# A change to a kernel

A Trainium2 kernel in raw Bass. Each change is traced through the code before it is run; then its result is given, and at the end why.

## The inputs

From the reference program:

~~~python
kernel_name = 'mk_metaformer_d2_conv_nchw96_09e4d5'
~~~

The reference program's inputs, by name, type and shape:

~~~text
x: float32 [2, 96, 256, 256]
L0_conv_qkv_w: float32 [288, 96]
L0_conv_qkv_b: float32 [288]
L0_conv_proj_w: float32 [96, 96]
L0_conv_proj_b: float32 [96]
L0_conv_rel_height: float32 [23, 16]
L0_conv_rel_width: float32 [23, 16]
L0_ffn_W1: float32 [384, 96]
L0_ffn_b1: float32 [384]
L0_ffn_W2: float32 [96, 384]
L0_ffn_b2: float32 [96]
L1_conv_f_w: float32 [96, 96]
L1_conv_f_b: float32 [96]
L1_conv_v_w: float32 [96, 96]
L1_conv_v_b: float32 [96]
L1_conv_proj_w: float32 [96, 96]
L1_conv_proj_b: float32 [96]
L1_conv_sim_alpha: float32 [1]
L1_conv_sim_beta: float32 [1]
L1_ffn_W1: float32 [384, 96]
L1_ffn_b1: float32 [384]
L1_ffn_W2: float32 [96, 384]
L1_ffn_b2: float32 [96]
~~~

## The kernel

This version passes the check below. Parts that the changes do not touch are left out, as marked.

~~~python
from collections import namedtuple
from contextlib import ExitStack
import numpy as np
import concourse.bass as bass
from concourse import mybir
ALU = mybir.AluOpType
ACT = mybir.ActivationFunctionType
AX = mybir.AxisListType
F32 = mybir.dt.float32
I32 = mybir.dt.int32
F16 = mybir.dt.float16
F8 = mybir.dt.float8e5
BATCH, C, SIDE = 2, 96, 256
# ... lines 14 to 21 left out
STRIPS = QS_ // WS
# ... lines 23 to 33 left out
TILES = NW // 2
HID = 4 * C
NK = HID // 128
E1, M1 = 4, 4
DC = C // E1
EM = E1 * M1
# ... lines 40 to 44 left out
N = QUADS * STRIPS
LAG_B = STRIPS + 2
LAG_C = 2 * STRIPS + 2
# ... lines 48 to 51 left out
        self.sem, self.count, self.lag = sem, count, lag
    def at(self, step, k):
        return step * self.count + (k + 1 - self.lag * self.count)
On = namedtuple("On", "ahead b1 b2 b c1 c2 c3 next_b next_c1 x2 reused")
def stage(n):
    return On(ahead=n + 1 < N, b1=n >= 1, b2=n >= 2, b=LAG_B <= n < LAG_B + N,
              c1=LAG_C <= n < LAG_C + N, c2=LAG_C < n <= LAG_C + N, c3=LAG_C + 1 < n <= LAG_C + N + 1,
              next_b=LAG_B <= n + 1 < LAG_B + N, next_c1=LAG_C <= n + 1 < LAG_C + N,
              x2=n + 2 < N, reused=n > LAG_B)
def build(nc, x, tok, consts, out, x2_kept, xn2_kept, sims_kept, top_xn, top_keys):
    with ExitStack() as ctx:
        def sb(name, shape, dt=F32):
            return ctx.enter_context(nc.sbuf_tensor(name, shape, dt))
        def signal(name, count, lag=0):
            return Signal(ctx.enter_context(nc.semaphore(name)), count, lag)
# ... lines 67 to 115 left out
        b2q = [sb(f"b2q{i}", [128, C], F16) for i in range(2)]
# ... lines 117 to 121 left out
        rs_b_chain = [sb(f"rn_{i}", [128, 32 + 12]) for i in range(4)]
        rs_x = sb("rs_x", [128, 12])
        rs_c_chain = [sb(f"rz_{i}", [128, TILES]) for i in range(4)]
        norm2 = sb("norm2", [128, 32])
        dots, cosines, sims, winners, ranks = (
            sb(name, [128, TILES * E1, M1]) for name in ("dots", "cosines", "sims", "winners", "ranks"))
# ... lines 128 to 130 left out
        mv_z = sb("mv_z", [128, TILES, 2])
# ... lines 132 to 135 left out
        y16c = sb("y16c", [128, 2, 4, C], F16)
# ... lines 137 to 146 left out
        headmask = sb("headmask", [C, E1, M1])
        order = sb("order", [128, TILES * E1, M1])
# ... lines 149 to 155 left out
        centre_b = sb("centre_b", [C, E1, M1])
        pooled_all = sb("pooled_all", [PROW, E1, M1])
        gathered = sb("gathered", [PROW, E1, M1])
# ... lines 159 to 162 left out
        agg = sb("agg", [C, E1, M1])
        mix_w = sb("mix_w", [128, 4, C])
        best = sb("best", [128, TILES * E1])
# ... lines 166 to 168 left out
        xc = [later[:, i * TILES * C:(i + 1) * TILES * C].rearrange("p (t c) -> p t c", c=C)
# ... lines 170 to 256 left out
        ft_flip = signal("ft_flip", 2, LAG_B)
        ft_ready = signal("ft_ready", 2, LAG_B)
        feat_ready = signal("feat_ready", 2, LAG_B)
        fsq_ready = signal("fsq_ready", 2, LAG_B)
        dots_ready = signal("dots_ready", 2, LAG_B)
        norm2_ready = signal("norm2_ready", 3, LAG_B)
        newton_n = signal("newton_n", 1, LAG_B)
        newton_d = signal("newton_d", 7, N - 1)
        cos_ready = signal("cos_ready", 1, LAG_B)
        exp_n_ready = signal("exp_n_ready", 1, LAG_B)
        best_step = signal("best_step", 7, LAG_B)
        simw_ready = signal("simw_ready", 1, LAG_B)
        simw_stored = semaphore("simw_stored")
        gather_ready = signal("gather_ready", 1, LAG_B)
        gather_added = signal("gather_added", 1, LAG_B)
        xc_loaded = semaphore("xc_loaded")
        simw_loaded = semaphore("simw_loaded")
        st_flip = signal("st_flip", 1, LAG_C)
        st_ready = signal("st_ready", 1, LAG_C)
# ... lines 276 to 282 stand in the diff
        zct_ready = signal("zct_ready", 2, LAG_C + 1)
        hc_ready = signal("hc_ready", 2 * NK, LAG_C + 1)
        hc_evac = signal("hc_evac", 2 * NK, LAG_C + 1)
        hc_biased = signal("hc_biased", 2 * NK, LAG_C + 1)
        hc_quant = signal("hc_quant", 2 * NK, LAG_C + 1)
        yc_ready = signal("yc_ready", 2, LAG_C + 2)
        yc_evac = signal("yc_evac", 2, LAG_C + 2)
        yc_biased = signal("yc_biased", 2, LAG_C + 2)
        xc_ready = signal("xc_ready", 2, LAG_C + 2)
        out_stored = semaphore("out_stored")
        centre_pe = signal("centre_pe", 3, 1)
        centre_dve = signal("centre_dve", 8, 1)
        newton_q = signal("newton_q", 8, 1)
        agg_pe = signal("agg_pe", 3, 2)
        agg_dve = signal("agg_dve", 5, 2)
        const_loaded = semaphore("const_loaded")
        layer1_loaded = semaphore("layer1_loaded")
        setup_dve = semaphore("setup_dve")
        gate = semaphore("gate")
# ... lines 302 to 308 left out
        def _(sp):
# ... lines 310 to 398 left out
            def store_sims(n):
                sp.wait_ge(simw_ready.sem, simw_ready.at(n, 1))
                sp.sem_inc(gate, 1)
                sp.dma_start(sims_kept[n - LAG_B, :, :], simw[:, :, :].rearrange("p t e -> p (t e)")
                             ).then_inc(simw_stored, 16)
            def load_b(n, par, reused):
# ... lines 405 to 407 left out
                sp.wait_ge(xn2_stored, (n - LAG_B) * 16 + 16)
                sp.sem_inc(gate, 1)
                sp.dma_start(xn2b[par].rearrange("p t c -> p (t c)"), xn2_kept[n - LAG_B, :, :]
# ... lines 411 to 418 left out
            def load_xc(n, par, reused):
# ... lines 420 to 424 left out
                sp.dma_start(xc[par].rearrange("p t c -> p (t c)"), x2_kept[n - LAG_C, :, :]
                             ).then_inc(xc_loaded, 16)
            def store_out(n, par):
                sp.wait_ge(xc_ready.sem, xc_ready.at(n, 2))
                sp.sem_inc(gate, 1)
                sp.dma_start(out[n - LAG_C - 2, :, :], xc[par].rearrange("p t c -> p (t c)")
                             ).then_inc(out_stored, 16)
            def strip(n, par, on, column=0):
# ... lines 433 to 437 left out
                if on.c3:
# ... lines 439 to 441 left out
                if on.c1:
                    load_xc(n, par, on.c3)
# ... lines 444 to 453 left out
            def drain(n, par, on):
                if on.c3:
                    store_out(n, par)
                if on.c1:
# ... lines 458 to 475 left out
            with sp.Fori(0, STRIPS - 1) as s:
                strip(s + 2, 0, stage(2))
            strip(LAG_B - 1, 1, stage(LAG_B - 1))
            for n in range(LAG_B, LAG_B + 2):
                strip(n, n % 2, stage(n))
            with sp.Fori(0, STRIPS // 2 - 3) as s:
                for par in range(2):
                    strip(2 * s + (LAG_B + 2 + par), par, stage(LAG_B + 2))
# ... lines 484 to 487 left out
            for j in range(2, STARTS + 1):
                first = max((j - 1) * COLUMN, LAG_C + 2)
                with sp.Fori(0, (j * COLUMN - 2 - first) // 2) as s:
# ... lines 491 to 500 left out
            with sp.Fori(0, STRIPS // 2) as s:
                for par in range(2):
                    drain(2 * s + (N + par), par, stage(N))
            for n in range(N + STRIPS, N + LAG_B):
                drain(n, n % 2, stage(n))
            with sp.Fori(0, STRIPS // 2 - 1) as s:
                for par in range(2):
                    drain(2 * s + (N + LAG_B + par), par, stage(N + LAG_B))
# ... lines 509 to 515 left out
        def _(pe):
# ... lines 517 to 538 left out
            def variance(n, c, on=None):
                if c == 0 and on and on.b:
                    pe.wait_ge(ft_ready.sem, ft_ready.at(n - 1, 2))
                elif c == 0 and on and on.b1:
# ... lines 543 to 549 left out
            def spread(n, c):
# ... lines 551 to 558 left out
                for j in range(4):
                    t = 4 * c + j
                    last = nc.tensor.transpose(work[spread_bank[c]][0:C, j * VT:(j + 1) * VT],
                                               rs_x[0:VT, t:t + 1].to_broadcast([VT, C]), ident[0:VT, 0:VT])
# ... lines 563 to 609 left out
            def attend(n, k, on):
# ... lines 611 to 629 left out
                def flip(p, e):
# ... lines 631 to 635 left out
                    if on.c3 and p == 1:
                        pe.wait_ge(yc_evac.sem, yc_evac.at(n, 1 + e))
# ... lines 638 to 641 left out
                    if on.c2 and p in (6, 7):
# ... lines 643 to 676 left out
                def flip_heads(b):
                    pe.wait_ge(heads_ready.sem, heads_ready.at(n, b + 1))
                    if b == 0:
# ... lines 680 to 685 left out
                        if on.c1:
# ... lines 687 to 705 left out
                for p in range(TILES):
                    if p + 1 < TILES:
                        scores(p + 1)
                    if p == 0:
                        if on.c3:
                            pe.wait_ge(hc_evac.sem, hc_evac.at(n - 1, 6))
                        if on.c2:
# ... lines 713 to 719 left out
                    if p == 2 and on.b:
                        for u in range(2):
# ... lines 722 to 724 left out
                            features(n, u)
                    if p == 3 and ahead:
                        variance(n + 1, 2, on)
                    if p == 4:
# ... lines 729 to 731 left out
                        if on.c2:
                            pe.wait_ge(zct_ready.sem, zct_ready.at(n, 2))
                        elif on.b:
                            pe.wait_ge(fsq_ready.sem, fsq_ready.at(n, 2))
                            pe.wait_ge(dots_ready.sem, dots_ready.at(n, 2))
# ... lines 737 to 753 left out
                    if p == 0:
                        if ahead:
                            mean(n + 1, 1)
                        if on.c3:
                            pe.wait_ge(exp_ready.sem, exp_ready.at(n, 2))
                            output_c(n, 0)
                            output_c(n, 1)
# ... lines 761 to 772 left out
                    if p == 3 and on.c2:
                        pe.wait_ge(fsq_ready.sem, fsq_ready.at(n, 2))
                        pe.wait_ge(dots_ready.sem, dots_ready.at(n, 2))
                        flip_zc(n, 0)
                        flip_zc(n, 1)
                    if p == 4 and on.c1:
                        if ahead:
                            pe.wait_ge(newton_x.sem, newton_x.at(n + 1, 1))
                        flip_sims(n, on)
# ... lines 782 to 798 left out
                    if on.c2 and p in (5, 6, 7):
                        pe.wait_ge(exp_ready.sem, exp_ready.at(n, 2 * p + 2))
                        hidden_c(n, 2 * p - 10)
                        hidden_c(n, 2 * p - 9)
# ... lines 803 to 807 left out
                if on.c1:
                    if on.c2:
# ... lines 810 to 816 left out
                if on.c1:
                    if on.c2:
# ... lines 819 to 869 left out
            def flip_features(n, u, par):
                if u == 0:
                    pe.wait_ge(b_loaded, (n - LAG_B) * 16 + 16)
# ... lines 873 to 878 left out
            def features(n, u):
                pe.wait_ge(ft_ready.sem, ft_ready.at(n, u + 1))
                for j in range(4):
                    last = mm(work[u][:, j * (C + EM):(j + 1) * (C + EM)], xn2_t[:, 4 * u + j, :],
                              wfa[:, :], start=True, stop=True)
                last.then_inc(feat_ready.sem, 1)
# ... lines 885 to 894 left out
            def flip_sims(n, on):
                pe.wait_ge(simw_loaded, (n - LAG_C) * 16 + 16)
                if on.b:
                    pe.wait_ge(ft_ready.sem, ft_ready.at(n, 2))
                for u in range(2):
                    last = nc.tensor.transpose(misc[:, u * 128:(u + 1) * 128],
                                               simw_c[:, 4 * u:4 * u + 4, :].rearrange("p t e -> p (t e)"),
                                               ident[:, :])
                last.then_inc(st_flip.sem, 1)
# ... lines 904 to 914 left out
            def hidden_c(n, i):
                u, k = i // NK, i % NK
                if k == 0:
                    pe.wait_ge(zct_ready.sem, zct_ready.at(n, u + 1))
                pe.wait_ge(hc_evac.sem, hc_evac.at(n, max(i - 1, 0)))
                pe.sem_inc(gate, 1)
                mm(hidden_bank[i % 2], w1q[1][:, k * 128:(k + 1) * 128], z8ct[:, u, :],
                   start=True, stop=True).then_inc(hc_ready.sem, 1)
            def output_c(n, u):
                pe.wait_ge(hc_quant.sem, hc_quant.at(n - 1, NK * (u + 1)))
                pe.sem_inc(gate, 1)
                for j in range(4):
                    for k in range(NK):
                        last = mm(fill[u][:, j * C:(j + 1) * C],
                                  h8c[:, k, u, j * 128:(j + 1) * 128], w2q[1][:, k, :],
                                  start=(k == 0), stop=(k == NK - 1))
                last.then_inc(yc_ready.sem, 1)
# ... lines 932 to 937 left out
                    flip_z(n, 1)
                    pe.wait_ge(zt_ready.sem, zt_ready.at(n, 2))
                    for i in range(2 * NK):
                        hidden(n, i)
                    output(n, 0)
                    output(n, 1)
                    pe.wait_ge(gather_added.sem, gather_added.at(n, 1))
                    pool(n - 1)
                    pool(n, SUMS + 2)
            def drain(n, k, on):
                if on.c3:
                    pe.wait_ge(hc_evac.sem, hc_evac.at(n, 0))
                    pe.wait_ge(y_evac.sem, y_evac.at(N, 0))
                    output_c(n, 0)
                    output_c(n, 1)
                if on.b:
                    pe.wait_ge(st_ready.sem, st_ready.at(n, 0))
# ... lines 955 to 980 stand in the diff
                    mix(n, 0, work)
                    mix(n, 1, work)
                if on.b:
                    gather(n, k % 2)
            def edge(r, n, centres, mixing, on):
                flat = gathered[:, :, :].rearrange("p e m -> p (e m)")
                if centres:
                    pe.wait_ge(centre_dve.sem, centre_dve.at(r, 1))
                if on.ahead:
                    pe.wait_ge(x1_ready.sem, x1_ready.at(n - 1, 2))
                    pe.wait_ge(q_stored.sem, q_stored.at(n, 6))
                else:
                    pe.wait_ge(st_ready.sem, st_ready.at(n, 0))
                    pe.wait_ge(mixed.sem, mixed.at(n, 0))
                if centres:
                    mm(misc[0:C, 0:M1], wft[:, :], pooled[:, :, :].rearrange("p a b -> p (a b)"),
                       start=True, stop=True).then_inc(centre_pe.sem, 1)
# ... lines 998 to 1047 left out
            with pe.Fori(3, 7) as r:
# ... lines 1049 to 1062 left out
        def _(act):
            run = nc.scalar.activation
            def setup():
                for sig in (squared, k_stored, v_stored, q_stored, exp_ready, heads_t_ready, zt_ready,
                            h_evac, h_quant, y_evac, ft_ready, fsq_ready, exp_n_ready, st_ready,
                            zct_ready, hc_evac, hc_quant, yc_evac):
# ... lines 1069 to 1074 left out
            def square(n, c):
                act.wait_ge(centred.sem, centred.at(n, c + 1))
                if c == 0:
# ... lines 1078 to 1080 left out
                    elif n > -2:
# ... lines 1082 to 1106 left out
            def attend(n, on):
# ... lines 1108 to 1114 left out
                for p in range(TILES):
# ... lines 1116 to 1140 left out
                    if p == 0:
                        if on.c3:
                            output_c(n, 0)
                            output_c(n, 1)
# ... lines 1145 to 1158 left out
                    if p == 3:
                        if on.c2:
                            store_zc(n, 0)
                            store_zc(n, 1)
# ... lines 1163 to 1167 left out
                    if p == 4:
# ... lines 1169 to 1171 left out
                        if on.c1:
# ... lines 1173 to 1179 left out
                    if on.c2 and p in (5, 6, 7):
                        hidden_c(n, 2 * p - 10)
                        hidden_c(n, 2 * p - 9)
                    if p == 6 and on.b:
                        similarity(n)
                    if on.c2 and p in (6, 7):
                        quantise_c(n, 2 * p - 12)
                        quantise_c(n, 2 * p - 11)
# ... lines 1188 to 1196 left out
                if on.c2:
                    quantise_c(n, 4)
                    quantise_c(n, 5)
# ... lines 1200 to 1235 left out
            def square_features(n, u):
                act.wait_ge(feat_ready.sem, feat_ready.at(n, u + 1))
                act.wait_ge(norm2_ready.sem, norm2_ready.at(n, 0))
                run(feat_sq[:, 4 * u:4 * u + 4, :],
                    work[u][:, 0:4 * (C + EM)].rearrange("p (t c) -> p t c", c=C + EM)[:, :, 0:C],
                    ACT.Square).then_inc(fsq_ready.sem, 1)
# ... lines 1242 to 1249 left out
            def store_zc(n, u):
                act.wait_ge(zct_flip.sem, zct_flip.at(n, u + 1))
                act.sem_inc(gate, 1)
                run(z8ct[:, u, :], work[u][0:C, :], ACT.Copy, saturate=False).then_inc(zct_ready.sem, 1)
            def hidden_c(n, i):
                act.wait_ge(hc_ready.sem, hc_ready.at(n, i + 1))
                act.wait_ge(hc_quant.sem, hc_quant.at(n, max(i - 3, 0)))
                run(h16c[:, i % 4, :], hidden_bank[i % 2], ACT.Copy).then_inc(hc_evac.sem, 1)
            def quantise_c(n, i):
                act.wait_ge(hc_biased.sem, hc_biased.at(n, i + 1))
                act.wait_ge(yc_ready.sem, yc_ready.at(n + 1, 0))
                act.sem_inc(gate, 1)
                run(h8c[:, i % NK, i // NK, :], h16c[:, i % 4, :], ACT.Copy, saturate=False
                    ).then_inc(hc_quant.sem, 1)
            def output_c(n, u):
                act.wait_ge(yc_ready.sem, yc_ready.at(n, u + 1))
                act.wait_ge(xc_ready.sem, xc_ready.at(n, 0))
                run(y16c[:, u, :, :], fill[u][:, 0:4 * C].rearrange("p (t c) -> p t c", c=C),
                    ACT.Copy).then_inc(yc_evac.sem, 1)
            def strip(n, on):
                attend(n, on)
                if not on.ahead:
                    ffn(n)
            def drain(n, on):
                if on.c3:
                    output_c(n, 0)
                    output_c(n, 1)
# ... lines 1277 to 1301 stand in the diff
                    square(n, c)
                for c in range(3):
                    store_keys(n, c)
            for i in range(6):
                store_queries(0, i)
            for n in range(2):
                strip(n, stage(n))
            with act.Fori(0, STRIPS) as s:
                strip(s + 2, stage(2))
            with act.Fori(0, STRIPS) as s:
                strip(s + LAG_B, stage(LAG_B))
            strip(LAG_C, stage(LAG_C))
            strip(LAG_C + 1, stage(LAG_C + 1))
            with act.Fori(0, N - 1 - (LAG_C + 2)) as s:
                strip(s + (LAG_C + 2), stage(LAG_C + 2))
            strip(N - 1, stage(N - 1))
            with act.Fori(0, LAG_B) as s:
                drain(s + N, stage(N))
            with act.Fori(0, LAG_C - LAG_B) as s:
                drain(s + (N + LAG_B), stage(N + LAG_B))
# ... lines 1322 to 1324 left out
        def _(dve):
            V = nc.vector
            def rsqrt_seed(chain, newton, parts, cols, at=0):
                v, y = (t[0:parts, at:at + cols] for t in (chain[0], chain[3]))
                V.tensor_scalar(y.bitcast(I32), v.bitcast(I32), -0.5, MAGIC, ALU.mult, ALU.add
                                ).then_inc(newton.sem, 1)
            def third_order(chain, step, parts, cols, newton, k, at=0):
# ... lines 1332 to 1337 left out
                V.scalar_tensor_tensor(a, b, -10.0 / 3.0, b, ALU.add, ALU.mult).then_inc(newton.sem, 1)
                dve.wait_ge(newton.sem, newton.at(step, k + 3))
                V.scalar_tensor_tensor(y, a, 5.0, y, ALU.add, ALU.mult).then_inc(newton.sem, 1)
            def second_order(chain, step, parts, cols, newton, k, finals, at=0):
# ... lines 1342 to 1347 left out
                for first, count, out_, done in finals:
                    V.scalar_tensor_tensor(out_, b[:, first:first + count], 1.5 * 0.375,
                                           y[:, first:first + count], ALU.add, ALU.mult
                                           ).then_inc(done.sem, 1)
            def rsqrt(chain, step, parts, cols, newton, base, finals, at=0):
                rsqrt_seed(chain, newton, parts, cols, at)
                third_order(chain, step, parts, cols, newton, base + 1, at)
                second_order(chain, step, parts, cols, newton, base + 5, finals, at)
            def cast_weights(layer):
# ... lines 1357 to 1362 left out
                V.tensor_copy(b2q[layer][:, :], b2e[:, :]).then_inc(setup_cast, 1)
                dve.wait_ge(setup_cast, 2 * layer + 2)
            def setup():
                for sig in (centred, newton_x, rstd_x, normed, max_ready, s_shifted, x1_ready,
                            sums_ready, heads_ready, ln1_bn, newton_c, ffn_bn, newton_f, rstd_f,
                            z_ready, h_biased, y_biased, x2_ready, dots_ready, norm2_ready, newton_n,
                            newton_d, cos_ready, best_step, simw_ready, gather_added, mixed, c_bn, newton_z, rstd_z, zc_ready,
                            hc_biased, yc_biased, xc_ready, centre_dve, newton_q, agg_dve):
# ... lines 1371 to 1377 left out
                for t in rs_b_chain:
# ... lines 1379 to 1385 left out
                V.tensor_copy(vrest[:, :, :, DH], vmask[:, None, :].to_broadcast([C, NW, NH]))
# ... lines 1387 to 1390 left out
            def centre_x(n, c):
                if c == 0:
                    if not isinstance(n, int) or n > 0:
                        dve.wait_ge(halo_ready.sem, halo_ready.at(n, 1))
                    elif n > -2:
# ... lines 1396 to 1401 left out
            def variance(n):
                dve.wait_ge(var_ready.sem, var_ready.at(n, 3))
                V.tensor_scalar(rs_b_chain[0][0:VT, 32:44], misc[0:VT, 0:12], 1e-6, None, ALU.add
# ... lines 1405 to 1410 left out
            def attend(n, on, par, slot):
                ahead, b1 = on.ahead, on.b1
                def normalise(b):
# ... lines 1414 to 1422 left out
                    V.tensor_tensor(heads_out[:, :, :, :].rearrange("p t i d -> p (t i) d"),
                                    groups[:, :, 0:DH],
                                    sums_inv[:, :, None].to_broadcast([128, 4 * NH, DH]), ALU.mult
                                    ).then_inc(heads_ready.sem, 1)
                def residual(b):
                    dve.wait_ge(proj_ready.sem, proj_ready.at(n, b + 1))
                    dve.wait_ge(res_loaded, n * 16 + 16)
                    V.tensor_tensor(x1[:, 4 * b:4 * b + 4, :], x_tok[:, 4 * b:4 * b + 4, :],
                                    misc[:, 0:4 * C].rearrange("p (t c) -> p t c", c=C), ALU.add
                                    ).then_inc(x1_ready.sem, 1)
                for p in range(TILES):
# ... lines 1434 to 1439 left out
                    V.tensor_tensor(shifted_r[:, p % 2, :, :].rearrange("p (e g) k -> p e g k", e=2),
                                    sc[:, :, :, MAIN:NKEY],
                                    maxes[:, p % 2, :, :, None].to_broadcast([128, 2, NG, REST]),
                                    ALU.subtract)
                    V.tensor_tensor(shifted[:, p % 2, :, :].rearrange("p (e g) k -> p e g k", e=2),
                                    sc[:, :, :, 0:MAIN],
                                    maxes[:, p % 2, :, :, None].to_broadcast([128, 2, NG, MAIN]),
                                    ALU.subtract).then_inc(s_shifted.sem, 1)
                    if p == 0:
                        if on.c2:
# ... lines 1450 to 1456 left out
                    if p == 1 and b1:
                        ffn_normalise(n - 1, 1, False, on.c2)
# ... lines 1459 to 1463 left out
                    if p == 2 and on.c3:
                        output_c(n, 0, par)
                        output_c(n, 1, par)
                    if p == 3:
# ... lines 1468 to 1470 left out
                        if on.c2:
                            normalise_c(n, 1 - par)
# ... lines 1473 to 1476 left out
                    if ahead and p == 4:
# ... lines 1478 to 1484 left out
                        rsqrt_seed(rs_b_chain, newton_x, parts, cols, at)
                        third_order(rs_b_chain, n + 1, parts, cols, newton_x, 2, at)
                    if p == 5:
                        if ahead:
                            at, parts, cols = (0, 128, 44) if on.b else (32, VT, 12)
                            finals = [(32 - at, 12, rs_x[0:parts, :], rstd_x)]
                            if on.b:
                                finals += [(0, 32, rs_b_chain[3][:, 0:32], newton_n)]
                            second_order(rs_b_chain, n + 1, parts, cols, newton_x, 6, finals, at)
                        elif on.b:
                            lone_root(n)
                        if on.b:
                            cosine(n)
# ... lines 1498 to 1505 left out
                    if p == 7:
# ... lines 1507 to 1509 left out
                        if on.c2:
                            hidden_c(n, 0)
                            hidden_c(n, 1)
# ... lines 1513 to 1515 left out
                        if on.c2:
                            hidden_c(n, 2)
                            hidden_c(n, 3)
# ... lines 1519 to 1526 left out
                if on.c2:
                    hidden_c(n, 4)
                    hidden_c(n, 5)
                if on.c1:
                    mix(n, 0, par, fill)
                if on.b:
                    best_of(n)
                if on.c1:
# ... lines 1535 to 1548 left out
            def ffn_normalise(n, u, with_stream, with_c=False):
                at, cols, base = (4 + TILES) * u, 4, 8 * u
                if with_c:
                    dve.wait_ge(c_bn.sem, c_bn.at(n + 1, 2))
                    V.tensor_scalar(rs_v[:, at + 4:at + 4 + TILES], mv_z[:, :, 1], 1e-5, None, ALU.add)
                dve.wait_ge(ffn_bn.sem, ffn_bn.at(n, 2 * u + 2))
                V.tensor_scalar(rs_v[:, at:at + 4], mv[:, 4 * u:4 * u + 4, 1], 1e-5, None, ALU.add
# ... lines 1556 to 1561 left out
                if with_c:
                    cols = 4 + TILES
                    finals += [(4, TILES, rs_c_chain[3][:, :], rstd_z)]
                rsqrt(rs_a_chain, n, 128, cols, newton_f, base + 1, finals, at)
# ... lines 1566 to 1575 left out
            def hidden(f, i):
                dve.wait_ge(h_evac.sem, h_evac.at(f, i + 1))
                V.tensor_scalar(h16[:, i % 4, :], h16[:, i % 4, :],
                                b1q[0][:, i % NK:i % NK + 1], 0.0, ALU.add, ALU.max
                                ).then_inc(h_biased.sem, 1)
            def output(f, u):
                dve.wait_ge(y_evac.sem, y_evac.at(f, u + 1))
                V.tensor_tensor(y16[:, u, :, :], y16[:, u, :, :],
                                b2q[0][:, None, :].to_broadcast([128, 4, C]), ALU.add
                                ).then_inc(y_biased.sem, 1)
                dve.wait_ge(y_biased.sem, y_biased.at(f, u + 1))
                V.tensor_tensor(x2[:, 4 * u:4 * u + 4, :], x1[:, 4 * u:4 * u + 4, :],
                                y16[:, u, :, :], ALU.add).then_inc(x2_ready.sem, 1)
# ... lines 1589 to 1593 left out
            def pool_stats(n):
# ... lines 1595 to 1600 left out
                V.tensor_scalar(rs_v[:, 4:4 + TILES], mv_c[:, :, 1], 1e-6, None, ALU.add)
                dve.wait_ge(xn2_ready.sem, xn2_ready.at(n, 0))
                V.tensor_copy(mr[:, :, 0], mv_c[:, :, 0])
            def strip(n, on, slot, par=0):
                attend(n, on, par, slot)
                if not on.ahead:
# ... lines 1607 to 1620 left out
                    rsqrt(rs_a_chain, 0, 128, TILES, last_root, 1, [(0, TILES, mr[:, :, 1], newton_c)], 4)
# ... lines 1622 to 1624 left out
            def compare(n, u):
                dve.wait_ge(feat_ready.sem, feat_ready.at(n, u + 1))
                dve.wait_ge(fsq_ready.sem, fsq_ready.at(n, u + 1))
                V.tensor_copy(dots[:, 16 * u:16 * u + 16, :].rearrange("p (t e) m -> p t (e m)", e=E1),
                              work[u][:, 0:4 * (C + EM)].rearrange("p (t c) -> p t c", c=C + EM)
                              [:, :, C:C + EM]).then_inc(dots_ready.sem, 1)
            def squares_sum(n, u):
                V.tensor_reduce(norm2[:, 16 * u:16 * u + 16],
                                feat_sq[:, 4 * u:4 * u + 4, :].rearrange("p t (e d) -> p (t e) d", d=DC),
                                AX.X, ALU.add).then_inc(norm2_ready.sem, 1)
            def lengths(n):
                dve.wait_ge(norm2_ready.sem, norm2_ready.at(n, 2))
                V.tensor_scalar(rs_b_chain[0][:, 0:32], norm2[:, :], 1e-24, None, ALU.max
                                ).then_inc(norm2_ready.sem, 1)
                dve.wait_ge(norm2_ready.sem, norm2_ready.at(n, 3))
            def lone_root(n):
                rsqrt(rs_b_chain, n, 128, TILES * E1, newton_d, 0,
                      [(0, TILES * E1, rs_b_chain[3][:, 0:32], newton_n)])
            def cosine(n):
                dve.wait_ge(newton_n.sem, newton_n.at(n, 1))
                V.tensor_tensor(cosines[:, :, :], dots[:, :, :],
                                rs_b_chain[3][:, 0:32, None].to_broadcast([128, TILES * E1, M1]), ALU.mult
                                ).then_inc(cos_ready.sem, 1)
            def best_of(n):
                def best_at():
                    return best[:, :, None].to_broadcast([128, TILES * E1, M1])
                dve.wait_ge(exp_n_ready.sem, exp_n_ready.at(n, 1))
                V.tensor_scalar(ranks[:, :, :], sims[:, :, :], 1.0, None, ALU.add).then_inc(best_step.sem, 1)
                dve.wait_ge(best_step.sem, best_step.at(n, 1))
                V.reciprocal(sims[:, :, :], ranks[:, :, :]).then_inc(best_step.sem, 1)
                dve.wait_ge(best_step.sem, best_step.at(n, 2))
                V.tensor_reduce(best[:, :], sims[:, :, :], AX.X, ALU.max).then_inc(best_step.sem, 1)
                dve.wait_ge(best_step.sem, best_step.at(n, 3))
                V.tensor_tensor(winners[:, :, :], sims[:, :, :], best_at(), ALU.is_equal
                                ).then_inc(best_step.sem, 1)
                dve.wait_ge(best_step.sem, best_step.at(n, 4))
                V.tensor_tensor(ranks[:, :, :], winners[:, :, :], order[:, :, :], ALU.mult
                                ).then_inc(best_step.sem, 1)
                dve.wait_ge(best_step.sem, best_step.at(n, 5))
                V.tensor_reduce(best[:, :], ranks[:, :, :], AX.X, ALU.max).then_inc(best_step.sem, 1)
                dve.wait_ge(best_step.sem, best_step.at(n, 6))
                V.tensor_tensor(winners[:, :, :], ranks[:, :, :], best_at(), ALU.is_equal
                                ).then_inc(best_step.sem, 1)
                dve.wait_ge(best_step.sem, best_step.at(n, 7))
                dve.wait_ge(simw_stored, (n - LAG_B) * 16 + 16)
                dve.wait_ge(gather_ready.sem, gather_ready.at(n, 0))
                V.tensor_tensor(simw[:, :, 0:EM], winners[:, :, :].rearrange("p (t e) m -> p t (e m)", e=E1),
                                sims[:, :, :].rearrange("p (t e) m -> p t (e m)", e=E1), ALU.mult
                                ).then_inc(simw_ready.sem, 1)
            def add_gathered(n):
                dve.wait_ge(gather_ready.sem, gather_ready.at(n, 1))
                V.tensor_tensor(sums_em[:, :], sums_em[:, :], pv[:, GATHERED:GATHERED + PROW], ALU.add
                                ).then_inc(gather_added.sem, 1)
            def mix(n, u, par, src):
                dve.wait_ge(mix_ready.sem, mix_ready.at(n, u + 1))
                dve.wait_ge(xc_loaded, (n - LAG_C) * 16 + 16)
                V.tensor_tensor(xc[par][:, 4 * u:4 * u + 4, :], xc[par][:, 4 * u:4 * u + 4, :],
                                src[u][:, 0:4 * C].rearrange("p (t c) -> p t c", c=C), ALU.add
                                ).then_inc(mixed.sem, 1)
            def stats_c(n, par):
                dve.wait_ge(mixed.sem, mixed.at(n - 1, 2))
                for t in range(TILES):
                    last = V.bn_stats(bn6_z[:, t, :], xc[par][:, t, :])
                last.then_inc(c_bn.sem, 1)
                dve.wait_ge(c_bn.sem, c_bn.at(n, 1))
                dve.sem_inc(gate, 1)
                for t in range(TILES):
                    last = V.bn_aggr(mv_z[:, t, :], bn6_z[:, t, :])
                last.then_inc(c_bn.sem, 1)
            def rsqrt_c(n):
                dve.wait_ge(c_bn.sem, c_bn.at(n, 2))
                V.tensor_scalar(rs_c_chain[0][:, :], mv_z[:, :, 1], 1e-5, None, ALU.add
                                ).then_inc(newton_z.sem, 1)
                dve.wait_ge(newton_z.sem, newton_z.at(n, 1))
                rsqrt(rs_c_chain, n, 128, TILES, newton_z, 1,
                      [(0, TILES, rs_c_chain[3][:, :], rstd_z)])
            def normalise_c(n, par):
                dve.wait_ge(rstd_z.sem, rstd_z.at(n, 1))
                dve.wait_ge(zct_flip.sem, zct_flip.at(n, 0))
                dve.sem_inc(gate, 1)
                for t in range(TILES):
                    last = V.tensor_scalar(z8c[:, t, :], xc[par][:, t, :], mv_z[:, t, 0:1],
                                           rs_c_chain[3][:, t:t + 1], ALU.subtract, ALU.mult, saturate=False)
                    if t % 4 == 3:
                        last.then_inc(zc_ready.sem, 1)
            def hidden_c(n, i):
                dve.wait_ge(hc_evac.sem, hc_evac.at(n, i + 1))
                V.tensor_scalar(h16c[:, i % 4, :], h16c[:, i % 4, :],
                                b1q[1][:, i % NK:i % NK + 1], 0.0, ALU.add, ALU.max
                                ).then_inc(hc_biased.sem, 1)
            def output_c(n, u, par):
                dve.wait_ge(yc_evac.sem, yc_evac.at(n, u + 1))
                V.tensor_tensor(y16c[:, u, :, :], y16c[:, u, :, :],
                                b2q[1][:, None, :].to_broadcast([128, 4, C]), ALU.add
                                ).then_inc(yc_biased.sem, 1)
                dve.wait_ge(yc_biased.sem, yc_biased.at(n, u + 1))
                V.tensor_tensor(xc[par][:, 4 * u:4 * u + 4, :], xc[par][:, 4 * u:4 * u + 4, :],
                                y16c[:, u, :, :], ALU.add).then_inc(xc_ready.sem, 1)
# ... lines 1723 to 1742 stand in the diff
                if on.c1:
# ... lines 1744 to 1752 stand in the diff
                    V.tensor_reduce(pooled[:, :, :], pool_parts[:, :, :].rearrange(
                        "p (r s) c -> p r c s", s=STRIPS // 2), AX.X, ALU.add).then_inc(centre_dve.sem, 1)
                if centres:
                    dve.wait_ge(centre_pe.sem, centre_pe.at(r, 1))
                    V.tensor_copy(centre[:, :], misc[0:C, 0:M1]).then_inc(centre_dve.sem, 1)
                    dve.wait_ge(centre_dve.sem, centre_dve.at(r, 2))
                    V.tensor_tensor(centre_sq[:, :], centre[:, :], centre[:, :], ALU.mult
                                    ).then_inc(centre_dve.sem, 1)
                if mixing:
                    dve.wait_ge(agg_pe.sem, agg_pe.at(r, 1))
                    V.memset(sums_em[:, :], 0.0)
                    V.tensor_tensor(gathered[:, :, :].rearrange("p e m -> p (e m)"),
                                    pooled_all[:, :, :].rearrange("p e m -> p (e m)"),
                                    work[0][0:PROW, 256:256 + EM], ALU.add).then_inc(agg_dve.sem, 1)
                    dve.wait_ge(agg_pe.sem, agg_pe.at(r, 2))
                    V.reciprocal(agg_r[:, :], work[0][0:C, 32:32 + EM]).then_inc(agg_dve.sem, 1)
                    dve.wait_ge(agg_dve.sem, agg_dve.at(r, 2))
# ... lines 1770 to 1772 left out
                    V.tensor_tensor(agg[:, :, :], agg_a[:, :].rearrange("p (e m) -> p e m", e=E1),
                                    headmask[:, :, :], ALU.mult).then_inc(agg_dve.sem, 1)
                if centres:
                    dve.wait_ge(centre_pe.sem, centre_pe.at(r, 2))
                    V.tensor_scalar(rs_b_chain[0][0:C, 0:M1], misc[0:C, 8:8 + M1], 1e-24, None, ALU.max
# ... lines 1778 to 1784 left out
                if centres:
                    dve.wait_ge(centre_dve.sem, centre_dve.at(r, 4))
                    root = rs_b_chain[3][0:C, 0:M1]
                    rsqrt(rs_b_chain, r, C, M1, newton_q, 0, [(0, M1, root, newton_q)])
# ... lines 1789 to 1792 left out
                    V.tensor_tensor(centre_b[:, :, :], headmask[:, :, :],
                                    centre_n[:, None, :].to_broadcast([C, E1, M1]), ALU.mult
# ... lines 1795 to 1797 left out
                    V.tensor_copy(pooled_all[:, :, :], pooled[:, :, :].rearrange(
                        "p (o a) b -> p o (a b)", o=1).to_broadcast([PROW, E1, M1])
# ... lines 1800 to 1803 left out
            for n in (-2, -1, 0):
# ... lines 1805 to 1808 left out
                rsqrt(rs_b_chain, n, VT, 12, newton_x, 1, [(0, 12, rs_x[0:VT, :], rstd_x)], 32)
# ... lines 1810 to 1815 left out
            edge(1, LAG_B, True, False)
            for k in range(STRIPS):
                strip(k + LAG_B, stage(LAG_B), k)
# ... lines 1819 to 1821 left out
            with dve.Fori(3, 7) as r:
# ... lines 1823 to 1831 left out
            with dve.Fori(0, STRIPS // 2) as s:
                for par in range(2):
                    drain(2 * s + (N + 2 + par), stage(N + 2), par)
            edge(9, N + LAG_B, False, True)
            with dve.Fori(0, STRIPS // 2) as s:
                for par in range(2):
                    drain(2 * s + (N + LAG_B + par), stage(N + LAG_B), par)
# ... lines 1839 to 1841 left out
        def _(pool):
            P = nc.gpsimd
# ... lines 1844 to 1847 left out
            def gather(n):
# ... lines 1849 to 1852 left out
                for r in range(2):
                    P.tensor_copy(xt[0:PROW, r, :, :, :],
# ... lines 1855 to 1859 left out
                for i in range(4):
                    for j in range(4):
                        w = 4 * i + j
                        last = P.tensor_copy(win_xn[:, w, :].rearrange("p (a b) -> p a b", b=KW),
# ... lines 1864 to 1867 left out
            def repeat_rest(n, i):
# ... lines 1869 to 1872 left out
                P.tensor_copy(win_rest[:, i % 2, :, :].rearrange("p w (i k) -> p w i k", i=NH),
                              win_xn[:, 4 * i:4 * i + 4, None, MAIN:NKEY].to_broadcast(
                                  [PROW, 4, NH, REST])).then_inc(rest_ready.sem, 1)
            def mask_values(n, i):
                pool.wait_ge(v_stored.sem, v_stored.at(n, 2 * i + 2))
                pool.sem_inc(gate, 1)
                P.tensor_tensor(vrest[:, 4 * i:4 * i + 4, :, 0:DH], vstage[:, i % 2, :, :, :],
                                vmask[:, None, :, None].to_broadcast([C, 4, NH, DH]), ALU.mult
                                ).then_inc(v_masked.sem, 1)
            def normalise_stream(n):
# ... lines 1883 to 1889 left out
                for t in range(TILES):
                    last = P.tensor_scalar(xn2[:, t, 0:C], x2[:, t, :], mr[:, t, 0:1], mr[:, t, 1:2],
# ... lines 1892 to 1895 left out
                by_half = xn2[:, :, :].rearrange("p (u a b) c -> p u a b c", u=2, a=2)
                P.tensor_tensor(xn2_half[:, :, :, :], by_half[:, :, 0], by_half[:, :, 1], ALU.add
                                ).then_inc(xn2_summed.sem, 1)
                pool.wait_ge(xn2_summed.sem, xn2_summed.at(n, 1))
                pool.sem_inc(gate, 1)
                P.tensor_tensor(xn2_sum[:, :, :], xn2_half[:, :, 0, :], xn2_half[:, :, 1, :], ALU.add
                                ).then_inc(xn2_summed.sem, 1)
            def keep_halo(n):
                pool.wait_ge(q_ready.sem, q_ready.at(n, 6))
                pool.sem_inc(gate, 1)
                pool.wait_ge(win_ready.sem, win_ready.at(n, 4))
                pool.sem_inc(gate, 1)
                P.tensor_copy(xn_flat[0:PROW, 0:TOP], xn_flat[0:PROW, NEW:STRIP]
                              ).then_inc(halo_ready.sem, 1)
                pool.wait_ge(k_loaded, n * (16 * NH) + 16 * NH)
                pool.sem_inc(gate, 1)
                P.tensor_copy(kst[0:C, 0:TOP], kst[0:C, NEW:STRIP]).then_inc(halo_ready.sem, 1)
# ... lines 1913 to 1918 stand in the diff
                if column:
                    take_top(column)
                elif on.ahead:
                    keep_halo(n)
                if on.b2:
                    normalise_stream(n - 2)
                mask_values(n, 1)
                repeat_rest(n, 3)
                mask_values(n, 2)
                mask_values(n, 3)
                if on.ahead:
                    gather(n + 1)
            setup()
            take_top(0)
            gather(0)
            strip(0, stage(0))
            strip(1, stage(1))
            strip(2, stage(2))
            for j in range(1, STARTS + 1):
                with pool.Fori(max((j - 1) * COLUMN, 3), j * COLUMN - 1) as n:
                    strip(n, stage(3))
                if j < STARTS:
                    strip(j * COLUMN - 1, stage(3), j)
# ... lines 1942 to 1947 stand in the diff
    big = np.zeros((BATCH, PROW, SIDE + 2 * HALO, SIDE + 2 * HALO), f)
    big[:, :C, HALO:-HALO, HALO:-HALO] = x
    big[:, C, HALO:-HALO, HALO:-HALO] = 1.0
    xs = np.empty((QUADS, STRIPS, PROW, WS, PADW), f)
    xq = np.empty((QUADS, C, QS_, QS_), f)
    for q in range(QUADS):
        b, c, r = q // 4, (q // 2) % 2, q % 2
        xq[q] = x[b, :, r * QS_:(r + 1) * QS_, c * QS_:(c + 1) * QS_]
        for t in range(STRIPS):
            top = r * QS_ + t * WS + 2 * HALO
            xs[q, t] = big[b, :, top:top + WS, c * QS_:c * QS_ + PADW]
    tops = np.empty((2, PROW, 2, 2 * HALO, PADW), f)
    for j in range(STARTS):
        b, c = j // FOLD, j % FOLD
        tops[j // 2, :, j % 2] = big[b, :, 0:2 * HALO, c * QS_:c * QS_ + PADW]
    strips = np.concatenate([tops.reshape(2, PROW, NEW), xs.reshape(N, PROW, NEW)], 0)
    w, bias = a["L0_conv_qkv_w"], a["L0_conv_qkv_b"]
# ... lines 1965 to 1974 left out
        at = ((h % 2) * NG + h // 2) * DH
        for par in range(2):
# ... lines 1977 to 2018 left out
    k["headmask"] = np.repeat((head[:, None] == np.arange(E1)[None]).astype(f)[:, :, None], M1, 2)
    k["order"] = np.broadcast_to(np.arange(M1, 0, -1).astype(f), (128, TILES * E1, M1))
# ... lines 2021 to 2053 left out
~~~

## The check

Each version is built for the chip and then run in the instruction-level simulator with its race detector on. The run must end, and the outputs must be finite and agree with the reference within bounds. A version can fail by a data race, a semaphore race, a deadlock, NaN or inf, wrong values, a read of memory that it has not written, or a refusal by the build. The simulator fills memory that was never written with NaN and refuses most reads of bytes that still belong to an earlier tile.

## Change 1, to the kernel above

~~~diff
--- before.py
+++ after.py
@@ -276,7 +276,7 @@
         mix_ready = signal("mix_ready", 2, LAG_C)
         mixed = signal("mixed", 2, LAG_C)
         c_bn = signal("c_bn", 2, LAG_C + 1)
-        newton_z = signal("newton_z", 8, N)
+        newton_z = signal("newton_z", 8, N + LAG_B)
         rstd_z = signal("rstd_z", 1, LAG_C + 1)
         zc_ready = signal("zc_ready", 2, LAG_C + 1)
         zct_flip = signal("zct_flip", 2, LAG_C + 1)
@@ -955,26 +955,22 @@
                     pe.wait_ge(zt_ready.sem, zt_ready.at(N, 0))
                     flip_features(n, 0, k % 2)
                     flip_features(n, 1, k % 2)
+                if on.c1:
+                    flip_sims(n, on)
                 if on.c2:
                     pe.wait_ge(mixed.sem, mixed.at(n, 0))
+                if on.b:
+                    features(n, 0)
+                    features(n, 1)
+                    pe.wait_ge(fsq_ready.sem, fsq_ready.at(n, 2))
+                    pe.wait_ge(dots_ready.sem, dots_ready.at(n, 2))
+                if on.c2:
                     flip_zc(n, 0)
                     flip_zc(n, 1)
                     if on.c3:
                         pe.wait_ge(yc_evac.sem, yc_evac.at(n, 2))
-                    for i in range(NK):
+                    for i in range(2 * NK):
                         hidden_c(n, i)
-                if on.c1:
-                    flip_sims(n, on)
-                if on.b:
-                    pe.wait_ge(zct_ready.sem, zct_ready.at(n, 2))
-                    features(n, 0)
-                    features(n, 1)
-                if on.c2:
-                    for i in range(NK, 2 * NK):
-                        hidden_c(n, i)
-                if on.b:
-                    pe.wait_ge(fsq_ready.sem, fsq_ready.at(n, 2))
-                    pe.wait_ge(dots_ready.sem, dots_ready.at(n, 2))
                 if on.c1:
                     if on.c2:
                         pe.wait_ge(zct_ready.sem, zct_ready.at(n, 2))
@@ -1277,25 +1273,22 @@
                 if on.b:
                     flip_features(n, 0)
                     flip_features(n, 1)
-                if on.c2:
-                    store_zc(n, 0)
-                    store_zc(n, 1)
-                    for i in range(NK):
-                        hidden_c(n, i)
-                        if i >= 1:
-                            quantise_c(n, i - 1)
                 if on.c1:
                     store_sims(n)
                 if on.b:
                     square_features(n, 0)
                     square_features(n, 1)
                 if on.c2:
-                    for i in range(NK, 2 * NK):
-                        hidden_c(n, i)
-                        quantise_c(n, i - 1)
-                    quantise_c(n, 2 * NK - 1)
+                    store_zc(n, 0)
+                    store_zc(n, 1)
                 if on.b:
                     similarity(n)
+                if on.c2:
+                    for i in range(2 * NK):
+                        hidden_c(n, i)
+                        if i >= 1:
+                            quantise_c(n, i - 1)
+                    quantise_c(n, 2 * NK - 1)
             setup()
             for n in (-2, -1, 0):
                 for c in range(3):
@@ -1723,20 +1716,28 @@
             def drain(n, on, par):
                 if on.c2:
                     stats_c(n, 1 - par)
-                    rsqrt_c(n)
-                    normalise_c(n, 1 - par)
-                if on.c3:
-                    output_c(n, 0, par)
-                    output_c(n, 1, par)
-                if on.c2:
-                    for i in range(NK):
-                        hidden_c(n, i)
                 if on.b:
                     compare(n, 0)
                     compare(n, 1)
                     squares_sum(n, 0)
                     squares_sum(n, 1)
                     lengths(n)
+                    dve.wait_ge(c_bn.sem, c_bn.at(n, 2))
+                    V.tensor_scalar(rs_b_chain[0][:, 32:32 + TILES], mv_z[:, :, 1], 1e-5, None, ALU.add)
+                    rsqrt(rs_b_chain, n, 128, 32 + TILES, newton_d, 0,
+                          [(0, TILES * E1, rs_b_chain[3][:, 0:32], newton_n),
+                           (32, TILES, rs_c_chain[3][:, :], rstd_z)])
+                elif on.c2:
+                    rsqrt_c(n)
+                if on.c2:
+                    normalise_c(n, 1 - par)
+                if on.b:
+                    cosine(n)
+                if on.c2:
+                    for i in range(NK):
+                        hidden_c(n, i)
+                if on.b:
+                    best_of(n)
                 if on.c2:
                     for i in range(NK, 2 * NK):
                         hidden_c(n, i)
@@ -1744,9 +1745,6 @@
                     mix(n, 0, par, work)
                     mix(n, 1, par, work)
                 if on.b:
-                    lone_root(n)
-                    cosine(n)
-                    best_of(n)
                     add_gathered(n)
             def edge(r, n, centres, mixing):
                 if centres:
@@ -1913,6 +1911,16 @@
             def take_top(j):
                 pool.wait_ge(top_loaded, 32 * j + 32)
                 pool.sem_inc(halo_ready.sem, 2)
+            def output_c(n, u, par):
+                pool.wait_ge(yc_evac.sem, yc_evac.at(n, u + 1))
+                pool.sem_inc(gate, 1)
+                P.tensor_tensor(y16c[:, u, :, :], y16c[:, u, :, :],
+                                b2q[1][:, None, :].to_broadcast([128, 4, C]), ALU.add
+                                ).then_inc(yc_biased.sem, 1)
+                pool.wait_ge(yc_biased.sem, yc_biased.at(n, u + 1))
+                pool.sem_inc(gate, 1)
+                P.tensor_tensor(xc[par][:, 4 * u:4 * u + 4, :], xc[par][:, 4 * u:4 * u + 4, :],
+                                y16c[:, u, :, :], ALU.add).then_inc(xc_ready.sem, 1)
             def strip(n, on, column=0):
                 mask_values(n, 0)
                 repeat_rest(n, 2)
@@ -1942,6 +1950,10 @@
             strip(N - 1, stage(N - 1))
             normalise_stream(N - 2)
             normalise_stream(N - 1)
+            with pool.Fori(0, (LAG_C + 2) // 2) as s:
+                for par in range(2):
+                    for u in range(2):
+                        output_c(2 * s + (N + par), u, par)
 def lay_out(a):
     f = np.float32
     x = a["x"]
~~~

### Trace

1. Hunks in order.
 - `newton_z` lag goes from N to N + LAG_B.
 - PE drain: `flip_sims` moves ahead of the `mixed` wait. `features` and its fsq/dots waits move ahead of `flip_zc`, and all 2·NK `hidden_c` follow in one run. Banks: misc, work[0/1], hidden_bank.
 - ACT drain: `store_sims` and `square_features` come before `store_zc`, then `similarity`, then hidden/quantise in one run.
 - DVE drain: `output_c` leaves. `rsqrt_c` is replaced, when on.b, by a write of `rs_b_chain[0][:, 32:40]` and one 40-column `rsqrt` on `newton_d` with two finals. `cosine` and `best_of` move up.
 - DVE drain tail: `lone_root`, `cosine` and `best_of` are removed there.
 - Pool: a new `output_c` over y16c, b2q[1] and xc, signalling yc_biased and xc_ready.
 - Pool end: 2 × (LAG_C + 2)//2 drain steps.

2. Signal arithmetic. `at` gives (step − lag)·count + k + 1, and the setup lists appear to supply the initial 1. With QUADS 8 and, by the loop sizes, STRIPS 16: N = 128, LAG_B = 18, LAG_C = 34. The drain runs n = 128 to 163. on.b holds for 128..145, c2 to 162 and c3 to 163.

3. `newton_z`. `rsqrt_c` is now reached only by `elif on.c2`, so first at n = 146 = N + LAG_B. There at(146, 1) = 2, met by the initial 1 plus the `tensor_scalar` increment. Each call adds 1 + 7 = 8, matching the count. At n = 162 the value is still in step. The new lag is right.

4. `newton_d`: lag N − 1, count 7. `lone_root` in strip 127 gives 7, and each combined `rsqrt` for 128..145 gives 7 more, since the finals go to `newton_n` and `rstd_z`. At n = 128, at(128, 1) = 9 = 1 + 7 + 1, met by that step's seed. `newton_n` and `rstd_z` each get one per step, as before. The counts agree.

5. Width: `rs_b_chain` tiles are [128, 32 + 12] = 44 columns, and the new use takes 0:40. The second final writes `rs_c_chain[3][:, :]`, [128, 8], the buffer `normalise_c` reads after `rstd_z.at(n, 1)`. Shapes and operands are legal for VectorE and SBUF.

6. Who orders the new write of columns 32:40 before its reader? The printed sequence on DVE is:
 - `lengths(n)` writes `rs_b_chain[0][:, 0:32]`, increments `norm2_ready`, and ends with `dve.wait_ge(norm2_ready.sem, norm2_ready.at(n, 3))`.
 - `dve.wait_ge(c_bn.sem, c_bn.at(n, 2))`, which covers mv_z.
 - `V.tensor_scalar(rs_b_chain[0][:, 32:32 + TILES], mv_z[:, :, 1], 1e-5, None, ALU.add)`, with no `then_inc`.
 - `rsqrt(...)`, whose first act is `rsqrt_seed`: `V.tensor_scalar(y.bitcast(I32), v.bitcast(I32), ...)` with v = `chain[0][0:128, 0:40]`. No wait precedes it.
 
 So the seed reads columns 32:40 straight after the instruction that writes them, with no semaphore between. Both waits in the neighbourhood precede the write, so neither can cover it.

7. Could same-engine order close step 6? The Trainium skill's VectorE page states that the DRAIN does not make a same-engine read-after-write safe: a tail of a tile just written was measured stale without a semaphore or an intervening op. There is no intervening DVE op here, and columns 32:40 are the tail of the seed's read. The replaced form closed this gap: `rsqrt_c` had `.then_inc(newton_z.sem, 1)` and `dve.wait_ge(newton_z.sem, newton_z.at(n, 1))` before its seed. `best_of` likewise waits on `best_step` between every pair of dependent ops. In `ffn_normalise` the unsignalled write to `rs_v` is followed by another DVE write to the same chain before `rsqrt`; its signalling line is left out. The new site has no later instruction to carry the completion. The pair is unordered on every trip, 128 to 145.

8. Remaining places. Pool `output_c`: xc_ready and yc_biased now come from Pool after DVE's strips. ACT's `output_c` waits `xc_ready.at(n, 0)`, so every older DVE increment has landed before `yc_evac` lets Pool start. Inside Pool, `yc_biased.at(n, u + 1)` separates the two ops. The trip count is 36, n = 128..163, matching c3. The operands are SBUF only, so Pool may read them.

9. Does Pool's write of xc[par] collide with DVE? `stats_c` and `normalise_c` at n read xc[1 − par]. `mix(n)` writes xc[par] only after `xc_loaded`. `load_xc`'s opening lines are left out, but SP issues it after `store_out`, which waits `xc_ready.at(n, 2)`. Earlier reads of xc[par] by `normalise_c(n − 1)` precede Pool through zc_ready, zct, hc_quant, yc_ready and yc_evac. No fault appears in the printed lines.

10. PSUM work banks. `features` at n writes work[u] after `mixed.at(n, 0)`, so DVE's previous mix reads are finished. `flip_zc` overwrites work[u] after `fsq_ready.at(n, 2)` and `dots_ready.at(n, 2)`, so ACT's square and DVE's compare are done. Mix follows `zct_ready.at(n, 2)`. These close.

11. Cycles. PE's features need ft_ready from ACT's `flip_features`, which comes early. `compare` needs fsq from `square_features`, now ahead of `store_zc`. `normalise_c` needs only DVE results and an older zct_flip, and it feeds `flip_zc` and `store_zc`. `cosine` precedes DVE's `hidden_c`, so `similarity` gets cos_ready before ACT's hidden run. `best_of` sits after four hidden ops and needs exp_n_ready, already produced. ACT's hidden 4 needs hc_quant of 1, already issued. No cycle is found.

12. Weighing. Counts, banks, the Pool hand-over and queue order hold as far as the printed lines show. The unsignalled write of `rs_b_chain[0][:, 32:40]`, read at once by `rsqrt_seed`, is unordered whatever the schedule and is met on the first drain step. The forecast is a data race reported on that SBUF range.

Verdict before the run: it fails with a data race (chance of passing: 8 in 100).

### Result

The version failed with a data race.

~~~text
RaceCondition: Single-core race (core 0)
READ(rn_0) without proper synchronization with prior op WRITE(rn_0) which is DVE instruction #20527, but this READ is only synchronized with DVE instructions through #20526.
Prior Instruction I-108907 : DVE TensorScalarPtr wait:S[c_bn]>=189 out=[dt.float32@rn_0_set+32:[[44, 128], [1, 8]]] in=[dt.float32@mv_z_set+1:[[16, 128], [2, 8]], 0.00001] op0=AluOpType.add reverse0=False op1=AluOpType.bypass reverse1=False apply_transpose=False is_tensor_scalar_addr=False is_scalar_tensor_tensor=False is_tensor_tensor_scan=False negate_second_output=False 
Current Instruction I-108908 : DVE TensorScalarPtr out=[dt.int32@rn_3_set:[[44, 128], [1, 40]]] in=[dt.int32@rn_0_set:[[44, 128], [1, 40]], -0.5, 1597463007] op0=AluOpType.mult reverse0=False op1=AluOpType.add reverse1=False apply_transpose=False is_tensor_scalar_addr=False is_scalar_tensor_tensor=False is_tensor_tensor_scan=False negate_second_output=False  update:S[newton_d]++1
~~~

## Trying a fix

Steps 6 and 7 found this. The write is #20527 to `rn_0` at +32, waiting `c_bn` >= 189, which is `c_bn.at(128, 2)`. The 40-column seed is synchronised only through #20526. Writing before `lengths(n)` lets its final `norm2_ready` wait cover both writes, with no new count.

~~~diff
--- before.py
+++ after.py
@@ -1722,7 +1722,7 @@
                     squares_sum(n, 0)
                     squares_sum(n, 1)
-                    lengths(n)
                     dve.wait_ge(c_bn.sem, c_bn.at(n, 2))
                     V.tensor_scalar(rs_b_chain[0][:, 32:32 + TILES], mv_z[:, :, 1], 1e-5, None, ALU.add)
+                    lengths(n)
                     rsqrt(rs_b_chain, n, 128, 32 + TILES, newton_d, 0,
                           [(0, TILES * E1, rs_b_chain[3][:, 0:32], newton_n),
~~~

The signalled maximum in `lengths` becomes the later of the two writes, and the wait on `norm2_ready.at(n, 3)` stands before the seed, so all 40 columns are ordered. The earlier `c_bn` wait needs only DVE work already issued. No count or tile size changes, and the previous step's reads of columns 32:40 are behind later waits. The remaining risk is a second fault in the Pool hand-over or the reordered drain, which the first stop may have hidden. Chance of passing: 85 in 100.

The patched version passed the check.

The run confirms that the 40-column seed is now ordered behind both writes and that no further fault stops the simulator; the patched version was not run on a chip. The patch cures the race. It adds no wait or increment and keeps every hunk of the change. It gives up only that `lengths(n)` could start before the `c_bn` wait.

## Why change 1 failed

A wait orders a read only behind instructions that the awaited count covers. The Trainium skill's VectorE page gives the chip's side: DRAIN does not make a same-engine read-after-write safe, while a semaphore or one intervening DVE op removes the measured staleness. By that page a chip is exposed too; staleness for this exact shape is not run. Before the change, `rsqrt_c` protected the pair with its `newton_z` increment and wait.

The trace in hindsight. Step 6 decided it, and step 7 tied it to the skill page. Recounted: `newton_d.at(128, 1)` is 9 and `newton_z.at(146, 1)` is 2; the Pool loop makes 18·2 = 36 steps. Step 11 miscounts: `NK` is 384 // 128 = 3, so `best_of` follows three `hidden_c` ops on DVE, not four. Its finding of no cycle does not depend on that number.

The initial 1 in step 2 rests on left-out setup lines, and the opening of `load_xc` in step 9 is left out too. The patched version keeps the lags, the Pool `output_c` and the reordered PE and ACT queues, so the simulator accepts what steps 3 to 5 and 8 to 11 concluded about them. Their behaviour on a chip is not run.

To carry over. When two computations are merged into one wider chain on VectorE, check that every write into the widened input either is signalled or is followed by a signalled compute instruction of the same engine, with a wait for that signal before the first read, or that an explicit drain stands between the last write and that read. A wait placed ahead of the write does not cover it.
